# A change to a kernel

A Trainium2 kernel in Tile for eight cores. Each change is traced through the code before it is run; then its result is given, and at the end why.

## The inputs

From the reference program:

~~~python
kernel_name = 'mk_decoder_preln_d1_seqx_r4_683c66'
~~~

The reference program's inputs, by name, type and shape, before any split over the cores:

~~~text
x: bfloat16 [32, 128, 256]
ctx_1024: bfloat16 [32, 128, 256]
L0_attn_Wq: bfloat16 [256, 256]
L0_attn_bq: bfloat16 [256]
L0_attn_Wk: bfloat16 [256, 256]
L0_attn_bk: bfloat16 [256]
L0_attn_Wv: bfloat16 [256, 256]
L0_attn_bv: bfloat16 [256]
L0_attn_Wo: bfloat16 [256, 256]
L0_attn_bo: bfloat16 [256]
L0_xattn_Wq: bfloat16 [256, 256]
L0_xattn_Wk: bfloat16 [256, 256]
L0_xattn_Wv: bfloat16 [256, 256]
L0_ffn_w1_w: bfloat16 [1024, 256]
L0_ffn_w1_s: bfloat16 [1024]
L0_ffn_w2_w: bfloat16 [1024, 256]
L0_ffn_w2_s: bfloat16 [1024]
L0_ffn_h1_w: bfloat16 [1024, 1024]
L0_ffn_h1_s: bfloat16 [1024]
L0_ffn_h2_w: bfloat16 [1024, 1024]
L0_ffn_h2_s: bfloat16 [1024]
L0_ffn_w3_w: bfloat16 [256, 1024]
L0_ffn_w3_s: bfloat16 [256]
~~~

## The kernel

This version passes the check below. Lines that stand in the diff are not repeated here, as marked.

~~~python
from concourse import bass, mybir
F32 = mybir.dt.float32
BF16 = mybir.dt.bfloat16
ACT = mybir.ActivationFunctionType
ALU = mybir.AluOpType
AX = mybir.AxisListType
GROUPS = [list(range(8))]
EIGHT = ("core_a", "core_b", "hbm")
# ... lines 9 to 14 stand in the diff
        "L0_ffn_w1_w": rows,
        "L0_ffn_w2_w": rows,
# ... lines 17 to 24 stand in the diff
    out = outs[0]
    with (
        tc.sbuf_pool(name="const", bufs=1) as cp,
        tc.sbuf_pool(name="work", bufs=2) as wp,
        tc.psum_pool(name="ps", bufs=2) as pp,
# ... lines 30 to 76 stand in the diff
        pool.affine_select(out=band[:], in_=band[:], compare_op=ALU.not_equal, fill=1.0,
                           base=0, pattern=[[-32, 4], [-16, 2], [-1, 16]], channel_multiplier=1)
# ... lines 79 to 128 stand in the diff
        h1a = single([128, 8, 8, 128], BF16, "h1_all")
        h2m = single([128, 8, 128], BF16, "h2_mine")
# ... lines 131 to 154 stand in the diff
                (h2a[:].rearrange("p r a b -> p r (a b)"), h2m[:].rearrange("p a b -> p (a b)")),
                (w3a[:].rearrange("p r a b -> p r (a b)"), w3m[:].rearrange("p a b -> p (a b)")),
            ]
            with tc.collective(replica_groups=GROUPS, shared_outs=[d for d, _ in pairs], sems=4) as cc:
                incs = []
                for (d, s), sem in zip(pairs, cc.sems):
# ... lines 161 to 167 stand in the diff
            rs = wp.tile([128, 1], F32, name="rs", bufs=4)
            xn = wp.tile([128, 256], BF16, name="xn", bufs=4)
            dve.bn_stats(out=st[:], in_=src)
# ... lines 171 to 350 stand in the diff
~~~

## The check

Each version is built for the chip and then run in the instruction-level simulator with its race detector on. The run must end, and the outputs must be finite and agree with the reference within bounds. A version can fail by a data race, a semaphore race, a deadlock, NaN or inf, wrong values, a read of memory that it has not written, or a refusal by the build. The simulator fills memory that was never written with NaN and refuses most reads of bytes that still belong to an earlier tile. Tile gives a tile its slot at its first write; tiles of one tag take their slots in the order in which the code first writes them, while other ready work may be reordered; a deadlock over slots is found when the kernel is built.

## Change 1, to the kernel above

~~~diff
--- before.py
+++ after.py
@@ -9,6 +9,7 @@
 NB = 4
 def input_shard_spec():
     rows = (EIGHT, None)
+    vec = (EIGHT,)
     return {
         "x": (EIGHT, None, None),
         "ctx_1024": (EIGHT, None, None),
@@ -17,8 +18,30 @@
         "L0_ffn_h1_w": rows,
         "L0_ffn_h2_w": rows,
         "L0_ffn_w3_w": rows,
-        "L0_ffn_w3_s": (EIGHT,),
+        "L0_ffn_w1_s": vec,
+        "L0_ffn_w2_s": vec,
+        "L0_ffn_h1_s": vec,
+        "L0_ffn_h2_s": vec,
+        "L0_ffn_w3_s": vec,
     }
+def merge(*gens):
+    live = [g if isinstance(g, tuple) else (g, 1) for g in gens]
+    while live:
+        for item in list(live):
+            g, n = item
+            for _ in range(n):
+                try:
+                    next(g)
+                except StopIteration:
+                    live.remove(item)
+                    break
+        yield
+def run(g):
+    for _ in g:
+        pass
+def chain(*gens):
+    for g in gens:
+        yield from g
 def kernel(tc, ins, outs):
     nc = tc.nc
     pe, dve, act, pool, sp = nc.tensor, nc.vector, nc.scalar, nc.gpsimd, nc.sync
@@ -30,47 +53,46 @@
     ):
         def single(shape, dtype, name):
             return cp.tile(shape, dtype, name=name)
-        def bank(name, tag="mm", bufs=2, dtype=F32):
+        def bank(tag, dtype=F32):
             n = 512 if dtype == F32 else 1024
-            return pp.tile([128, n], dtype, name=name, tag=tag, bufs=bufs)
-        x_bf = single([128, NB, 256], BF16, "x_bf")
-        ctx_bf = single([128, NB, 256], BF16, "ctx_bf")
-        wnat = {}
-        sp.dma_start(out=x_bf[:], in_=ins["x"].rearrange("b s d -> s b d"))
-        for n in ("L0_attn_Wq", "L0_attn_Wk", "L0_attn_Wv"):
-            wnat[n] = single([128, 2, 256], BF16, n)
-            act.dma_start(out=wnat[n][:], in_=ins[n].rearrange("(m p) i -> p m i", p=128))
-        vecs = single([36, 128], BF16, "vecs")
-        act.dma_start(out=vecs[0:2, :], in_=ins["L0_attn_bq"].rearrange("(m p) -> m p", p=128))
-        act.dma_start(out=vecs[2:4, :], in_=ins["L0_attn_bk"].rearrange("(m p) -> m p", p=128))
-        for i, n in enumerate(("w1_s", "w2_s", "h1_s", "h2_s")):
-            act.dma_start(out=vecs[4 + 8 * i : 12 + 8 * i, :],
-                          in_=ins["L0_ffn_" + n].rearrange("(m p) -> m p", p=128))
-        bv_bc = single([128, 256], BF16, "bv_bc")
-        bo_bc = single([128, 256], BF16, "bo_bc")
-        sp.dma_start(out=bv_bc[:], in_=ins["L0_attn_bv"][:].unsqueeze(0).broadcast_to([128, 256]))
-        sp.dma_start(out=bo_bc[:], in_=ins["L0_attn_bo"][:].unsqueeze(0).broadcast_to([128, 256]))
-        sp.dma_start(out=ctx_bf[:], in_=ins["ctx_1024"].rearrange("b s d -> s b d"))
-        for n in ("L0_xattn_Wk", "L0_xattn_Wv", "L0_attn_Wo", "L0_xattn_Wq"):
-            wnat[n] = single([128, 2, 256], BF16, n)
-            sp.dma_start(out=wnat[n][:], in_=ins[n].rearrange("(m p) i -> p m i", p=128))
-        w1n = single([128, 256], BF16, "w1n")
-        w2n = single([128, 256], BF16, "w2n")
-        h1n = single([128, 1024], BF16, "h1n")
-        h2n = single([128, 1024], BF16, "h2n")
-        w3n = single([32, 1024], BF16, "w3n")
-        s3 = single([32, 1], BF16, "s3")
-        for t, n in ((w1n, "w1_w"), (w2n, "w2_w"), (h1n, "h1_w"), (h2n, "h2_w"), (w3n, "w3_w")):
-            sp.dma_start(out=t[:], in_=ins["L0_ffn_" + n][:, :])
-        sp.dma_start(out=s3[:], in_=ins["L0_ffn_w3_s"][:].unsqueeze(1))
+            return pp.tile([128, n], dtype, name=tag + "_ps", tag=tag, bufs={"mm": 2, "f": 2, "s": 4}[tag])
+        bias = single([128, 4, 256], BF16, "bias")
+        dve.memset(bias[:], 0.0)
         ident = single([128, 128], BF16, "ident")
         pool.memset(ident[:], 0.0)
         pool.affine_select(out=ident[:], in_=ident[:], compare_op=ALU.not_equal, fill=1.0,
                            base=0, pattern=[[-1, 128]], channel_multiplier=1)
-        causal = single([128, 4, 128], BF16, "causal")
-        pool.memset(causal[:], 1.0)
-        pool.affine_select(out=causal[:], in_=causal[:], compare_op=ALU.is_ge, fill=0.0,
-                           base=0, pattern=[[0, 4], [1, 128]], channel_multiplier=-1)
+        ones = single([128, 128], BF16, "ones")
+        dve.memset(ones[:], 1.0)
+        x_bf = single([128, NB, 256], BF16, "x_bf")
+        ctx_bf = single([128, NB, 256], BF16, "ctx_bf")
+        wnat = {}
+        def load_w(eng, n):
+            wnat[n] = single([128, 2, 256], BF16, n)
+            eng.dma_start(out=wnat[n][:], in_=ins["L0_" + n].rearrange("(m p) i -> p m i", p=128))
+        def load_ffn(eng, n, p):
+            t = single([p, ins["L0_ffn_" + n + "_w"].shape[1]], BF16, n + "n")
+            s = single([p, 1], BF16, n + "s")
+            eng.dma_start(out=t[:], in_=ins["L0_ffn_" + n + "_w"][:, :])
+            eng.dma_start(out=s[:], in_=ins["L0_ffn_" + n + "_s"][:].unsqueeze(1))
+            return t, s
+        sp.dma_start(out=x_bf[:], in_=ins["x"].rearrange("b s d -> s b d"))
+        load_w(act, "attn_Wq")
+        load_w(sp, "attn_Wk")
+        load_w(act, "attn_Wv")
+        for i, n in enumerate(("bq", "bk", "bv", "bo")):
+            (sp, act)[i % 2].dma_start(out=bias[0:1, i, :], in_=ins["L0_attn_" + n][:].unsqueeze(0))
+        sp.dma_start(out=ctx_bf[:], in_=ins["ctx_1024"].rearrange("b s d -> s b d"))
+        load_w(sp, "xattn_Wk")
+        nat = {}
+        nat["w1"] = load_ffn(sp, "w1", 128)
+        nat["w2"] = load_ffn(sp, "w2", 128)
+        load_w(sp, "xattn_Wv")
+        load_w(sp, "attn_Wo")
+        load_w(sp, "xattn_Wq")
+        nat["h1"] = load_ffn(sp, "h1", 128)
+        nat["h2"] = load_ffn(sp, "h2", 128)
+        nat["w3"] = load_ffn(sp, "w3", 32)
         par = single([128, 2], F32, "par")
         band = single([128, 4, 2, 16], F32, "band")
         pool.memset(band[:], 0.0)
@@ -79,50 +101,49 @@
         dve.tensor_reduce(out=par[:], in_=band[:].rearrange("p j a d -> p a j d"), axis=AX.XY, op=ALU.add)
         parq = single([128, 2], F32, "parq")
         dve.tensor_scalar(out=parq[:], in0=par[:], scalar1=0.25, scalar2=None, op0=ALU.mult)
+        halfneg = single([128, 1], F32, "halfneg")
+        pool.memset(halfneg[:], -0.5)
+        causal = single([128, 4, 128], BF16, "causal")
+        pool.memset(causal[:], 1.0)
+        pool.affine_select(out=causal[:], in_=causal[:], compare_op=ALU.is_ge, fill=0.0,
+                           base=0, pattern=[[0, 4], [1, 128]], channel_multiplier=-1)
+        v1 = [single([128, 16, 17], BF16, f"v1_{b}") for b in range(NB)]
+        v2 = [single([128, 16, 17], BF16, f"v2_{b}") for b in range(NB)]
+        for t in v1 + v2:
+            pool.memset(t[:, :, 16:17], 1.0)
         esel = single([128, 4, 128], BF16, "esel")
         pool.memset(esel[:], 0.0)
         for j in range(4):
             pool.affine_select(out=esel[:], in_=esel[:], compare_op=ALU.not_equal, fill=1.0,
                                base=-32 * j, pattern=[[-1, 4], [0, 128]], channel_multiplier=1)
-        halfneg = single([128, 1], F32, "halfneg")
-        pool.memset(halfneg[:], -0.5)
         negm = [single([128, 4, 32], BF16, f"negm{i}") for i in range(2)]
         for t in negm:
             pool.memset(t[:], 0.0)
-        v1 = [single([128, 16, 17], BF16, f"v1_{b}") for b in range(NB)]
-        v2 = [single([128, 16, 17], BF16, f"v2_{b}") for b in range(NB)]
-        for t in v1 + v2:
-            pool.memset(t[:, :, 16:17], 1.0)
-        def transposes(dst, srcs):
-            t = bank("tp", tag="tp", dtype=BF16)
-            w = srcs[0].shape[0]
-            n = len(srcs)
-            for i, s in enumerate(srcs):
-                pe.transpose(t[:, i * w : (i + 1) * w], s, ident[0:w, 0:w])
-            return t[:, 0 : n * w], dst
-        evac_turn = [0]
-        def evac(dst, src):
-            evac_turn[0] += 1
-            if evac_turn[0] % 2:
-                dve.tensor_copy(out=dst, in_=src)
-            else:
-                act.copy(out=dst, in_=src)
-        svec = single([128, 36], F32, "svec")
-        t = bank("tp", tag="tp", dtype=BF16)
-        pe.transpose(t[:, 0:36], vecs[:], ident[0:36, 0:36])
-        dve.tensor_copy(out=svec[:], in_=t[:, 0:36])
+        def a_copy(dst, src):
+            act.copy(out=dst, in_=src)
+        def d_copy(dst, src):
+            dve.tensor_copy(out=dst, in_=src)
         wT = {}
-        def prep(n):
+        def prep(n, copy):
             wT[n] = single([128, 2, 256], BF16, n + "T")
-            nat = wnat[n]
-            t = bank("tp", tag="tp", dtype=BF16)
+            t = bank("mm", BF16)
             for kb in range(2):
                 for mb in range(2):
                     c = kb * 256 + mb * 128
-                    pe.transpose(t[:, c : c + 128], nat[:, mb, kb * 128 : kb * 128 + 128], ident[:])
-            evac(wT[n][:].rearrange("p a b -> p (a b)"), t[:, 0:512])
-        for n in ("L0_attn_Wq", "L0_attn_Wk", "L0_attn_Wv"):
-            prep(n)
+                    pe.transpose(t[:, c : c + 128], wnat[n][:, mb, kb * 128 : kb * 128 + 128], ident[:])
+            copy(wT[n][:].rearrange("p a b -> p (a b)"), t[:, 0:512])
+        def prep_masked(n):
+            wT[n] = single([128, 2, 2, 256], BF16, n + "T")
+            m = single([128, 2, 2, 256], BF16, n + "m")
+            for p in range(2):
+                dve.tensor_scalar(out=m[:, p], in0=wnat[n][:], scalar1=parq[:, p : p + 1], scalar2=None, op0=ALU.mult)
+            t = bank("mm", BF16)
+            for kb in range(2):
+                for p in range(2):
+                    for mb in range(2):
+                        c = (kb * 4 + p * 2 + mb) * 128
+                        pe.transpose(t[:, c : c + 128], m[:, p, mb, kb * 128 : kb * 128 + 128], ident[:])
+            act.copy(out=wT[n][:].rearrange("p a b c -> p (a b c)"), in_=t[:])
         fm = single([128, 2, 2, 128], BF16, "w12_mine")
         fa = single([128, 8, 2, 2, 128], BF16, "w12_all")
         h1m = single([128, 8, 128], BF16, "h1_mine")
@@ -131,24 +152,38 @@
         h2a = single([128, 8, 8, 128], BF16, "h2_all")
         w3m = single([128, 8, 32], BF16, "w3_mine")
         w3a = single([128, 8, 8, 32], BF16, "w3_all")
-        w3s = single([32, 1024], BF16, "w3s")
+        def scaled(n, extra=None):
+            t, s = nat[n]
+            o = single(list(t.shape), BF16, n + "sc")
+            if extra is None:
+                dve.tensor_scalar(out=o[:], in0=t[:], scalar1=s[:], scalar2=None, op0=ALU.mult)
+            else:
+                dve.tensor_scalar(out=o[:], in0=t[:], scalar1=s[:], scalar2=extra, op0=ALU.mult, op1=ALU.mult)
+            return o
         def ffn_prep():
-            t = bank("tp", tag="tp", dtype=BF16)
-            for w, nat in enumerate((w1n, w2n)):
+            srcs = (scaled("w1", 0.5), scaled("w2"))
+            yield
+            t = bank("f", BF16)
+            for w, o in enumerate(srcs):
                 for kb in range(2):
                     c = (w * 2 + kb) * 128
-                    pe.transpose(t[:, c : c + 128], nat[:, kb * 128 : kb * 128 + 128], ident[:])
-            evac(fm[:].rearrange("p a b c -> p (a b c)"), t[:, 0:512])
-            for nat, m in ((h1n, h1m), (h2n, h2m)):
-                t = bank("tp", tag="tp", dtype=BF16)
+                    pe.transpose(t[:, c : c + 128], o[:, kb * 128 : kb * 128 + 128], ident[:])
+            a_copy(fm[:].rearrange("p a b c -> p (a b c)"), t[:, 0:512])
+            yield
+            for n, m in (("h1", h1m), ("h2", h2m)):
+                o = scaled(n)
+                yield
+                t = bank("f", BF16)
                 for kb in range(8):
-                    pe.transpose(t[:, kb * 128 : kb * 128 + 128], nat[:, kb * 128 : kb * 128 + 128], ident[:])
-                evac(m[:].rearrange("p a b -> p (a b)"), t[:])
-            dve.tensor_scalar(out=w3s[:], in0=w3n[:], scalar1=s3[:], scalar2=None, op0=ALU.mult)
-            t = bank("tp", tag="tp", dtype=BF16)
+                    pe.transpose(t[:, kb * 128 : kb * 128 + 128], o[:, kb * 128 : kb * 128 + 128], ident[:])
+                a_copy(m[:].rearrange("p a b -> p (a b)"), t[:])
+                yield
+            o = scaled("w3")
+            yield
+            t = bank("f", BF16)
             for kb in range(8):
-                pe.transpose(t[:, kb * 32 : kb * 32 + 32], w3s[:, kb * 128 : kb * 128 + 128], ident[0:32, 0:32])
-            evac(w3m[:].rearrange("p a b -> p (a b)"), t[:, 0:256])
+                pe.transpose(t[:, kb * 32 : kb * 32 + 32], o[:, kb * 128 : kb * 128 + 128], ident[0:32, 0:32])
+            a_copy(w3m[:].rearrange("p a b -> p (a b)"), t[:, 0:256])
             pairs = [
                 (fa[:].rearrange("p r a b c -> p r (a b c)"), fm[:].rearrange("p a b c -> p (a b c)")),
                 (h1a[:].rearrange("p r a b -> p r (a b)"), h1m[:].rearrange("p a b -> p (a b)")),
@@ -161,7 +196,8 @@
                     incs.append(cc.remote_dma_broadcast_einops(d, s, remote_sem=sem, repeat="R p f -> S p R f"))
                 for (d, s), sem, inc in zip(pairs, cc.sems, incs):
                     cc.wait_inc(sem, inc, acquire=[d])
-        def layernorm(src, name):
+            yield
+        def layernorm(src):
             st = wp.tile([128, 6], F32, name="st", bufs=4)
             mv = wp.tile([128, 2], F32, name="mv", bufs=4)
             ve = wp.tile([128, 1], F32, name="ve", bufs=4)
@@ -171,180 +207,229 @@
             dve.bn_aggr(out=mv[:], in_=st[:])
             dve.tensor_scalar(out=ve[:], in0=mv[:, 1:2], scalar1=1e-5, scalar2=None, op0=ALU.add)
             pool.tensor_tensor(out=rs[:], in0=ve[:], in1=halfneg[:], op=ALU.pow)
+            yield
             dve.tensor_scalar(out=xn[:], in0=src, scalar1=mv[:, 0:1], scalar2=rs[:],
                               op0=ALU.subtract, op1=ALU.mult)
             return xn
-        def flip(src, dst):
-            t = bank("tp", tag="tp", dtype=BF16)
+        def flip(src, dst, copy):
+            t = bank("mm", BF16)
             for kb in range(2):
                 pe.transpose(t[:, kb * 128 : kb * 128 + 128], src[:, kb * 128 : kb * 128 + 128], ident[:])
-            evac(dst, t[:, 0:256])
-        x0 = single([128, NB, 256], F32, "x0")
+            copy(dst, t[:, 0:256])
+        def flat(t):
+            return t.rearrange("p a b -> p (a b)")
+        def heads(t):
+            return t.rearrange("p (h d) -> p h d", h=16)
         x1 = single([128, NB, 256], F32, "x1")
         x2 = single([128, NB, 256], F32, "x2")
-        kTe = single([128, NB, 2, 2, 128], BF16, "kTe")
+        kT = single([128, NB, 2, 2, 128], BF16, "kT")
         x3T = single([128, 2, NB, 128], BF16, "x3T")
-        def tok_major(xT, w):
-            ps = bank("mm")
+        def tok_major(ps, xT, w, bi=None):
             for kb in range(2):
                 pe.matmul(ps[:, 0:256], lhsT=xT[:, kb, :], rhs=wT[w][:, kb, :],
-                          start=(kb == 0), stop=(kb == 1))
-            return ps
-        def chan_major(ps, col, xT, w):
+                          start=(kb == 0), stop=(kb == 1 and bi is None))
+            if bi is not None:
+                pe.matmul(ps[:, 0:256], lhsT=ones[:], rhs=bias[:, bi, :], start=False, stop=True)
+        def chan_major(ps, col, xT, w, bi=None):
             for mb in range(2):
+                dst = ps[:, col + mb * 128 : col + mb * 128 + 128]
                 for kb in range(2):
-                    pe.matmul(ps[:, col + mb * 128 : col + mb * 128 + 128],
-                              lhsT=wT[w][:, kb, mb * 128 : mb * 128 + 128], rhs=xT[:, kb, :],
-                              start=(kb == 0), stop=(kb == 1))
+                    pe.matmul(dst, lhsT=w(kb, mb), rhs=xT[:, kb, :],
+                              start=(kb == 0), stop=(kb == 1 and bi is None))
+                if bi is not None:
+                    pe.matmul(dst, lhsT=bias[:, bi, mb * 128 : mb * 128 + 128], rhs=ones[:], start=False, stop=True)
+        def plain(n):
+            return lambda kb, mb: wT[n][:, kb, mb * 128 : mb * 128 + 128]
         def ctx_side(b):
             cT = wp.tile([128, 2, 128], BF16, name="cT", bufs=2)
-            flip(ctx_bf[:, b, :], cT[:].rearrange("p a b -> p (a b)"))
-            ps = bank("mm")
-            chan_major(ps, 0, cT, "L0_xattn_Wk")
-            src = ps[:, 0:256].rearrange("p (m t) -> p m t", m=2)
-            act.activation(out=kTe[:, b, :, 0, :], in_=src, func=ACT.Copy, scale=parq[:, 0:1])
-            dve.tensor_scalar(out=kTe[:, b, :, 1, :], in0=src, scalar1=parq[:, 1:2], scalar2=None, op0=ALU.mult)
-            ps = tok_major(cT, "L0_xattn_Wv")
-            evac(v2[b][:, :, 0:16], ps[:, 0:256].rearrange("p (h d) -> p h d", h=16))
+            flip(ctx_bf[:, b, :], flat(cT[:]), a_copy)
+            yield
+            ps = bank("mm")
+            for p in range(2):
+                chan_major(ps, p * 256, cT, lambda kb, mb: wT["xattn_Wk"][:, kb, p, mb * 128 : mb * 128 + 128])
+            a_copy(kT[:, b].rearrange("p a b c -> p (a b c)"), ps[:])
+            yield
+            ps = bank("mm")
+            tok_major(ps, cT, "xattn_Wv")
+            a_copy(v2[b][:, :, 0:16], heads(ps[:, 0:256]))
+            yield
         def pv(pt, v):
             ps = bank("mm")
             for h in range(16):
                 blk, j, pr = h // 8, (h % 8) // 2, h % 2
-                pe.matmul(ps[:, h * 17 : h * 17 + 17], lhsT=pt[j][:, (blk * 2 + pr) * 128 : (blk * 2 + pr) * 128 + 128],
+                c = (blk * 2 + pr) * 128
+                pe.matmul(ps[:, h * 17 : h * 17 + 17], lhsT=pt[j][:, c : c + 128],
                           rhs=v[:, h, :], start=True, stop=True)
             return ps[:, 0:272].rearrange("p (h e) -> p h e", e=17)
         def attn1(b):
-            xn = layernorm(x_bf[:, b, :], "ln1")
-            pool.tensor_tensor(out=x0[:, b, :], in0=x_bf[:, b, :], in1=bo_bc[:], op=ALU.add)
-            xT = wp.tile([128, 2, 128], BF16, name="xT", bufs=2)
-            flip(xn, xT[:].rearrange("p a b -> p (a b)"))
-            ps = bank("mm")
-            chan_major(ps, 0, xT, "L0_attn_Wq")
-            chan_major(ps, 256, xT, "L0_attn_Wk")
-            e = wp.tile([128, 4, 128], BF16, name="e", bufs=2)
-            r = wp.tile([128, 4, 128], BF16, name="r", bufs=2)
-            for i in range(4):
-                s = ps[:, i * 128 : i * 128 + 128]
-                act.activation(out=e[:, i, :], in_=s, func=ACT.Exp, bias=svec[:, i : i + 1])
-                dve.tensor_scalar(out=r[:, i, :], in0=s, scalar1=svec[:, i : i + 1], scalar2=0.0,
-                                  op0=ALU.add, op1=ALU.max)
+            xn = yield from layernorm(x_bf[:, b, :])
+            yield
+            xT = wp.tile([128, 2, 128], BF16, name="xT", bufs=4)
+            flip(xn, flat(xT[:]), a_copy)
+            yield
+            ps = bank("mm")
+            chan_major(ps, 0, xT, plain("attn_Wq"), 0)
+            chan_major(ps, 256, xT, plain("attn_Wk"), 1)
+            e = wp.tile([128, 512], BF16, name="e", bufs=2)
+            act.activation(out=e[:], in_=ps[:], func=ACT.Exp)
+            yield
+            e1 = wp.tile([128, 512], BF16, name="e1", bufs=2)
+            dve.tensor_scalar(out=e1[:], in0=e[:], scalar1=1.0, scalar2=None, op0=ALU.min)
             qk = wp.tile([128, 4, 128], BF16, name="qk", bufs=2)
-            dve.scalar_tensor_tensor(out=qk[:], in0=e[:], scalar=1.0, in1=r[:], op0=ALU.min, op1=ALU.add)
+            dve.scalar_tensor_tensor(out=flat(qk[:]), in0=ps[:], scalar=1.0, in1=e1[:], op0=ALU.add, op1=ALU.max)
             qm = wp.tile([128, 2, 2, 128], BF16, name="qm", bufs=2)
             for p in range(2):
                 dve.tensor_scalar(out=qm[:, :, p, :], in0=qk[:, 0:2, :], scalar1=par[:, p : p + 1],
                                   scalar2=None, op0=ALU.mult)
-            psv = tok_major(xT, "L0_attn_Wv")
-            dve.tensor_tensor(out=v1[b][:, :, 0:16], in0=psv[:, 0:256].rearrange("p (h d) -> p h d", h=16),
-                              in1=bv_bc[:].rearrange("p (h d) -> p h d", h=16), op=ALU.add)
-            pts = []
-            sb = [bank(f"s{j}", tag="s", bufs=4) for j in range(4)]
+            psv = bank("mm")
+            tok_major(psv, xT, "attn_Wv", 2)
+            a_copy(v1[b][:, :, 0:16], heads(psv[:, 0:256]))
+            yield
+            sb = [bank("s") for j in range(4)]
             for blk in range(2):
                 for j in range(4):
                     g = slice(32 * j, 32 * j + 32)
                     pe.matmul(sb[j][:, blk * 256 : blk * 256 + 256], lhsT=qk[g, 2 + blk, :],
                               rhs=qm[g, blk, :, :], start=True, stop=True)
+            yield
+            pts = []
             for j in range(4):
-                pt = wp.tile([128, 512], BF16, name="pt", bufs=8)
-                dve.tensor_tensor(out=pt[:], in0=sb[j][:], in1=causal[:].rearrange("p a b -> p (a b)"), op=ALU.mult)
-                pts.append(pt)
+                pt = wp.tile([128, 4, 128], BF16, name="pt", bufs=8)
+                if j % 2 == 0:
+                    dve.tensor_tensor(out=flat(pt[:]), in0=sb[j][:], in1=flat(causal[:]), op=ALU.mult)
+                else:
+                    a_copy(flat(pt[:]), sb[j][:])
+                    pool.affine_select(out=pt[:], in_=pt[:], compare_op=ALU.is_ge, fill=0.0,
+                                       base=0, pattern=[[0, 4], [1, 128]], channel_multiplier=-1)
+                pts.append(flat(pt[:]))
+            yield
+            yield
             o = pv(pts, v1[b])
             den = wp.tile([128, 16, 1], F32, name="den", bufs=2)
             rec = wp.tile([128, 16, 1], F32, name="rec", bufs=2)
             dve.tensor_scalar(out=den[:], in0=o[:, :, 16:17], scalar1=1e-6, scalar2=None, op0=ALU.add)
             dve.reciprocal(out=rec[:], in_=den[:])
             ao = wp.tile([128, 256], BF16, name="ao", bufs=2)
-            dve.tensor_tensor(out=ao[:].rearrange("p (h d) -> p h d", h=16), in0=o[:, :, 0:16],
-                              in1=rec[:].broadcast_to([128, 16, 16]), op=ALU.mult)
+            dve.tensor_tensor(out=heads(ao[:]), in0=o[:, :, 0:16], in1=rec[:].broadcast_to([128, 16, 16]), op=ALU.mult)
+            yield
             aT = wp.tile([128, 2, 128], BF16, name="aT", bufs=2)
-            flip(ao, aT[:].rearrange("p a b -> p (a b)"))
-            ps = tok_major(aT, "L0_attn_Wo")
-            dve.tensor_tensor(out=x1[:, b, :], in0=ps[:, 0:256], in1=x0[:, b, :], op=ALU.add)
+            flip(ao, flat(aT[:]), a_copy)
+            yield
+            ps = bank("mm")
+            tok_major(ps, aT, "attn_Wo", 3)
+            dve.tensor_tensor(out=x1[:, b, :], in0=ps[:, 0:256], in1=x_bf[:, b, :], op=ALU.add)
+            yield
         def attn2(b):
-            xn = layernorm(x1[:, b, :], "ln2")
-            xT = wp.tile([128, 2, 128], BF16, name="xT", bufs=2)
-            flip(xn, xT[:].rearrange("p a b -> p (a b)"))
-            ps = bank("mm")
-            chan_major(ps, 0, xT, "L0_xattn_Wq")
+            xn = yield from layernorm(x1[:, b, :])
+            yield
+            xT = wp.tile([128, 2, 128], BF16, name="xT", bufs=4)
+            flip(xn, flat(xT[:]), a_copy)
+            yield
+            ps = bank("mm")
+            chan_major(ps, 0, xT, plain("xattn_Wq"))
             q = wp.tile([128, 2, 128], BF16, name="q2", bufs=2)
-            evac(q[:].rearrange("p a b -> p (a b)"), ps[:, 0:256])
-            sb = [bank(f"s{j}", tag="s", bufs=4) for j in range(4)]
+            a_copy(flat(q[:]), ps[:, 0:256])
+            yield
+            sb = [bank("s") for j in range(4)]
             for blk in range(2):
                 for j in range(4):
                     g = slice(32 * j, 32 * j + 32)
                     pe.matmul(sb[j][:, blk * 256 : blk * 256 + 256], lhsT=q[g, blk, :],
-                              rhs=kTe[g, b, blk, :, :], start=True, stop=True)
+                              rhs=kT[g, b, :, blk, :], start=True, stop=True)
+            yield
             nm = negm[b % 2]
             for j in range(4):
                 dve.tensor_reduce(out=nm[:, j, 0:4], in_=sb[j][:].rearrange("p (s k) -> p s k", s=4),
                                   axis=AX.X, op=ALU.max, negate=True)
-            t = bank("tp", tag="tp", dtype=BF16)
-            pe.transpose(t[:, 0:128], nm[:].rearrange("p a b -> p (a b)"), ident[:])
+            yield
+            t = bank("mm", BF16)
+            pe.transpose(t[:, 0:128], flat(nm[:]), ident[:])
             nmT = wp.tile([128, 128], BF16, name="nmT", bufs=2)
-            evac(nmT[:], t[:, 0:128])
-            sb = [bank(f"s{j}", tag="s", bufs=4) for j in range(4)]
+            a_copy(nmT[:], t[:, 0:128])
+            yield
+            sb = [bank("s") for j in range(4)]
             for s in range(4):
                 for j in range(4):
                     g = slice(32 * j, 32 * j + 32)
                     dst = sb[j][:, s * 128 : s * 128 + 128]
-                    pe.matmul(dst, lhsT=kTe[g, b, s // 2, s % 2, :], rhs=q[g, s // 2, :], start=True, stop=False)
+                    pe.matmul(dst, lhsT=kT[g, b, s % 2, s // 2, :], rhs=q[g, s // 2, :], start=True, stop=False)
                     pe.matmul(dst, lhsT=esel[g, s, :], rhs=nmT[g, :], start=False, stop=True)
+            yield
             pts = []
             for j in range(4):
-                pt = wp.tile([128, 512], BF16, name="pt", bufs=8)
+                pt = wp.tile([128, 512], BF16, name="pt2", bufs=8)
                 act.activation(out=pt[:], in_=sb[j][:], func=ACT.Exp)
                 pts.append(pt)
+            yield
             o = pv(pts, v2[b])
             rec = wp.tile([128, 16, 1], F32, name="rec", bufs=2)
             dve.reciprocal(out=rec[:], in_=o[:, :, 16:17])
             ao = wp.tile([128, 256], F32, name="ao2", bufs=2)
-            dve.tensor_tensor(out=ao[:].rearrange("p (h d) -> p h d", h=16), in0=o[:, :, 0:16],
-                              in1=rec[:].broadcast_to([128, 16, 16]), op=ALU.mult)
-            pool.tensor_tensor(out=x2[:, b, :], in0=ao[:], in1=x1[:, b, :], op=ALU.add)
-            xn = layernorm(x2[:, b, :], "ln3")
-            flip(xn, x3T[:, :, b, :])
-        for n in ("L0_attn_Wo", "L0_xattn_Wk", "L0_xattn_Wv", "L0_xattn_Wq"):
-            prep(n)
-        for b in range(NB):
-            attn1(b)
-            if b == 0:
-                ffn_prep()
-        for b in range(NB):
-            ctx_side(b)
-            attn2(b)
-        def scale_of(i, mb):
-            return svec[:, 4 + 8 * i + mb : 5 + 8 * i + mb]
-        hA = single([128, 8, 512], BF16, "hA")
-        hB = single([128, 8, 512], BF16, "hB")
-        hC = single([128, 8, 512], BF16, "hC")
-        for mb in range(8):
-            pa, pb = bank("s", tag="s", bufs=4), bank("s", tag="s", bufs=4)
-            for w, ps in ((0, pa), (1, pb)):
-                for kb in range(2):
-                    pe.matmul(ps[:], lhsT=fa[:, mb, w, kb, :], rhs=x3T[:, kb, :, :].rearrange("p a b -> p (a b)"),
-                              start=(kb == 0), stop=(kb == 1))
-            g = wp.tile([128, 512], BF16, name="g", bufs=2)
-            act.activation(out=g[:], in_=pa[:], func=ACT.Silu, scale=scale_of(0, mb))
-            dve.scalar_tensor_tensor(out=hA[:, mb, :], in0=pb[:], scalar=scale_of(1, mb), in1=g[:],
-                                     op0=ALU.mult, op1=ALU.mult)
-        for wa, src, dst, si in ((h1a, hA, hB, 2), (h2a, hB, hC, 3)):
+            dve.tensor_tensor(out=heads(ao[:]), in0=o[:, :, 0:16], in1=rec[:].broadcast_to([128, 16, 16]), op=ALU.mult)
+            dve.tensor_tensor(out=x2[:, b, :], in0=ao[:], in1=x1[:, b, :], op=ALU.add)
+            yield
+            xn = yield from layernorm(x2[:, b, :])
+            yield
+            flip(xn, x3T[:, :, b, :], a_copy)
+            yield
+        y = single([128, NB, 256], BF16, "y")
+        every = [single([128, 8, 256], BF16, f"every{b}") for b in range(NB)]
+        outv = out.rearrange("(r b) s d -> b s r d", r=8)
+        stages = {}
+        def ffn(b0, b1):
+            n = (b1 - b0) * 128
+            hA = single([128, 8, n], BF16, f"hA{b0}")
+            hB = single([128, 8, n], BF16, f"hB{b0}")
+            hC = single([128, 8, n], BF16, f"hC{b0}")
+            xin = [x3T[:, kb, b0:b1, :].rearrange("p a b -> p (a b)") for kb in range(2)]
             for mb in range(8):
-                ps = bank("s", tag="s", bufs=4)
+                ps = bank("f")
+                pu, pw = ps[:, 0:n], ps[:, 256 : 256 + n]
+                for w, dst in enumerate((pu, pw)):
+                    for kb in range(2):
+                        pe.matmul(dst, lhsT=fa[:, mb, w, kb, :], rhs=xin[kb], start=(kb == 0), stop=(kb == 1))
+                g = wp.tile([128, n], F32, name="g", bufs=2)
+                t = wp.tile([128, n], F32, name="t", bufs=2)
+                act.activation(out=g[:], in_=pu, func=ACT.Tanh)
+                dve.scalar_tensor_tensor(out=t[:], in0=g[:], scalar=1.0, in1=pu, op0=ALU.add, op1=ALU.mult)
+                dve.tensor_tensor(out=hA[:, mb, :], in0=pw, in1=t[:], op=ALU.mult)
+                yield
+            for wa, src, dst in ((h1a, hA, hB), (h2a, hB, hC)):
+                for m0 in range(0, 8, 2):
+                    ps = bank("f")
+                    for i in range(2):
+                        for kb in range(8):
+                            pe.matmul(ps[:, i * 256 : i * 256 + n], lhsT=wa[:, m0 + i, kb, :], rhs=src[:, kb, :],
+                                      start=(kb == 0), stop=(kb == 7))
+                    act.activation(out=dst[:, m0 : m0 + 2, :], in_=ps[:].rearrange("p (a n) -> p a n", a=2)[:, :, 0:n],
+                                   func=ACT.Gelu)
+                    yield
+            for b in range(b0, b1):
+                ps = bank("f")
+                c = (b - b0) * 128
                 for kb in range(8):
-                    pe.matmul(ps[:], lhsT=wa[:, mb, kb, :], rhs=src[:, kb, :], start=(kb == 0), stop=(kb == 7))
-                act.activation(out=dst[:, mb, :], in_=ps[:], func=ACT.Gelu, scale=scale_of(si, mb))
-        y = single([128, NB, 256], BF16, "y")
-        for b in range(NB):
-            ps = bank("mm")
-            for kb in range(8):
-                pe.matmul(ps[:, 0:256], lhsT=hC[:, kb, b * 128 : b * 128 + 128], rhs=w3a[:, :, kb, :],
-                          start=(kb == 0), stop=(kb == 7))
-            dve.tensor_tensor(out=y[:, b, :], in0=ps[:, 0:256], in1=x2[:, b, :], op=ALU.add)
-        every = single([128, 8, NB, 256], BF16, "every")
-        ev = every[:].rearrange("p r b d -> p r (b d)")
-        with tc.collective(replica_groups=GROUPS, shared_outs=[ev], sems=1) as cc:
-            inc = cc.remote_dma_broadcast_einops(ev, y[:].rearrange("p b d -> p (b d)"), remote_sem=cc.sems[0],
-                                                 repeat="R p f -> S p R f")
-            cc.wait_inc(cc.sems[0], inc, acquire=[ev])
-        sp.dma_start(out=out.rearrange("(r b) s d -> s (r b) d", r=8),
-                     in_=every[:].rearrange("p r b d -> p (r b) d"))
+                    pe.matmul(ps[:, 0:256], lhsT=hC[:, kb, c : c + 128], rhs=w3a[:, :, kb, :],
+                              start=(kb == 0), stop=(kb == 7))
+                dve.tensor_tensor(out=y[:, b, :], in0=ps[:, 0:256], in1=x2[:, b, :], op=ALU.add)
+                with tc.collective(replica_groups=GROUPS, shared_outs=[every[b][:]], sems=1) as cc:
+                    inc = cc.remote_dma_broadcast_einops(every[b][:], y[:, b, :], remote_sem=cc.sems[0],
+                                                         repeat="R p f -> S p R f")
+                    cc.wait_inc(cc.sems[0], inc, acquire=[every[b][:]])
+                sp.dma_start(out=outv[b], in_=every[b][:])
+                yield
+        prep("attn_Wq", d_copy)
+        prep("attn_Wk", a_copy)
+        prep("attn_Wv", d_copy)
+        def late_prep():
+            prep_masked("xattn_Wk")
+            yield
+            prep("attn_Wo", a_copy)
+            yield
+            prep("xattn_Wv", d_copy)
+            yield
+            prep("xattn_Wq", a_copy)
+            yield
+        run(merge(attn1(0), attn1(1), chain(late_prep(), ctx_side(0), ctx_side(1)), ffn_prep()))
+        run(merge(attn2(0), attn2(1), chain(ctx_side(2), ctx_side(3))))
+        run(merge(chain(merge(attn1(2), attn1(3)), merge(attn2(2), attn2(3))), ffn(0, 2)))
+        run(ffn(2, 4))
~~~

### Trace

1. The diff in order.
- `vec = (EIGHT,)`: all five ffn scale vectors are now sharded, 128 entries per core (w3: 32).
- `merge`, `run`, `chain`: drive generators and fix the order of the code.
- `bank(tag, dtype)`: PSUM tags mm 2, f 2, s 4.
- Loads: `bias` [128,4,256] zeroed, row 0 filled by DMA; `ones`; `load_w`, `load_ffn`; `vecs`, `svec`, `bv_bc`, `bo_bc`, `x0` removed.
- Constants reordered; `prep(n, copy)`, `prep_masked` for Wk; `scaled`; `ffn_prep` as a generator.
- `layernorm`, `ctx_side`, `attn1`, `attn2` as generators; `kT` replaces `kTe`; elu rewritten; half the masks move to `affine_select`.
- `ffn(b0, b1)` on 256 columns, Silu through Tanh; four `every{b}` tiles and four collectives; three merges and a final ffn.

2. Space. PSUM: 2 + 2 + 4 = 8 tiles of 2 KiB, exactly the eight banks. SBUF const, largest parts: h1a and h2a 32 KiB, hA/hB/hC twice 24 KiB, every 16 KiB, fa 8 KiB, weights and copies about 17 KiB, the rest under 45 KiB. About 140 KiB plus a small work pool stays far below the roughly 208 KiB usable.

3. Names in a bufs=1 pool: does a name repeat? `n + "n"`, `n + "s"`, `n + "sc"` give w1n, w1s, w1sc; `n + "T"` gives attn_WqT; masked Wk has xattn_Wkm; `hA{b0}` gives hA0 and hA2; `every{b}` 0..3. No two agree.

4. Biases. `dve.memset(bias[:], 0.0)` fills all partitions before the DMA to `bias[0:1, i, :]`; Tile orders the overlap. In `tok_major`, ones.T @ bias[:, bi, :] sums 128 rows of which only row 0 is nonzero, so each token gets the bias. In `chan_major`, lhsT is bias[:, bi, 128 columns] and rhs is ones: out[channel, token] is the bias. Indices 0 bq, 1 bk, 2 bv, 3 bo match the enumerate. The flags are start at kb 0, none at kb 1, stop on the bias matmul. The next group's start clears the bits of the whole bank, but the previous group is complete and its data remain, as the Trainium skill states on PSUM accumulation.

5. Elu. The old code had min(e,1) + max(x,0). The new one has max(x+1, min(e^x,1)). For x = 2: max(3,1) = 3. For x = -1: max(0, 0.37) = 0.37. Equal, since e^x is at least x+1. `in0=ps[:]` is the only PSUM input; e1 is in SBUF.

6. Masked Wk. `m[:, p]` scales output rows by parq per partition; the channel is mb*128 + partition, so the mask is that of the old evacuation. The factor 0.25 is exact in bf16. Columns (kb*4+p*2+mb)*128 run 0 to 896+128 = 1024, one bf16 bank, and match the flat order of wT [128,2,2,256]. In `ctx_side`, columns p*256+mb*128 match kT[:, b] as (p, m, t). Readers: `kT[g, b, :, blk, :]` gives 256 columns by p; `kT[g, b, s % 2, s // 2, :]` with s = blk*2+p. Consistent. The lambda over p is called in its own trip, so late binding does no harm.

7. Scores. sb[j] is written only by row group 32j, so the row tiles of one set of four never share a bank. `pv` reads c = (blk*2+pr)*128, in the order of qm. For odd j, `affine_select` keeps query - key >= 0 on pt [128,4,128], the same predicate as `causal`. It works in SBUF after the ACT copy, so GpSimd meets no PSUM.

8. Written before read in code order? `attn1` reads attn_Wo in its eleventh trip; `late_prep` makes it in round 2. masked Wk is made in round 1, xattn_Wv in round 3, and ctx_side(0) starts after round 4. The first merge ends with ctx 0, 1 and all weights done, so attn2(0), attn2(1) find kT and v2. ctx 2, 3 run in the second merge, ahead of attn2(2), attn2(3). ffn(0,2) reads x3T bands 0 and 1, x2 and fa, all produced by then.

9. Slots, mm with two. Across a yield only attn1's `ps` stays live, for qk. Round 4: ps of batch 0 takes one slot, ps of batch 1 the other, then late_prep's bank must wait. Does the release of ps0 need that later bank? Its readers are exp, then e1 and qk; those need e, e1 and qk slots (two each, two batches live) and no mm tile. ps0 frees, late_prep proceeds, psv follows. No cycle. Every other mm tile is read in its own step.

10. Slots, s with four. attn1(0) holds four; attn1(1)'s four wait in the same round. The first set is released by multiplies and copies into pt, eight slots for 2*4 tiles. In attn2 the first set of batch 0 is freed by reduces into the fixed `negm`, then batch 1's set goes in; batch 0's second set needs only reduce1. pt2 has eight. The wait on a later-coded reader is legal because that reader is otherwise ready work. xn, xT, st, mv, ve, rs have four for two live; ao, aT, q2, nmT, cT have two for two at most. In the third merge, `chain` puts attn2(2), attn2(3) after attn1, so the counts hold. Tag f belongs to one generator at a time, each bank consumed in its step.

11. FFN. w1 carries 0.5: u = x/2, and (tanh u + 1)*u = silu(x). hA = pw*t. Each DVE instruction takes one PSUM input (pu, then pw). Scaling rows per core before the transpose equals scaling output channels. `scalar1=s[:]` in bf16 beside the immediate 0.5 is legal: the Trainium skill says a pointer scalar is read at its own dtype and immediates are fp32. Gelu reads [128,2,256] into dst[:, m0:m0+2, :]; the last trip m0 = 6 ends at 8. hC columns c = 0 and 128 stay inside n = 256.

12. Collectives. `every[b][:]` is [128,8,256] and y[:, b, :] [128,256], fitting "R p f -> S p R f" as in the weight exchange. Each has its own destination tile and is first written by that broadcast; `wait_inc(..., acquire=[every[b][:]])` precedes the output DMA. outv[b] is (s, r, d), matching the tile; the four DMAs cover disjoint batches. Could a semaphore be recycled between successive collectives and meet early increments? The handshake is inside `tc.collective`, which is not printed, so this stays open as a residual risk. All cores run the same order, so no cross-core cycle appears.

13. Weighing. No certain fault turned up. The riskiest new access is the remote write into every[b] while attention of batches 2 and 3 still runs; `cc.wait_inc(cc.sems[0], inc, acquire=[every[b][:]])` with a separate tile per batch closes it for the data. The second risk, slots under merging, closes by step 9's independent readers. The forecast is a pass.

Verdict before the run: it passes the check (chance of passing: 77 in 100).

### Result

The version passed the check.

## Why change 1 passed

A near version read memory that it had not written, or went out of bounds:

~~~text
concourse.bass_interp.WorkerFailure: Worker process crashed during simulation: 1 (exit code 1), 2 (exit code 1), 3 (exit code 1), 6 (exit code 1), 7 (exit code 1), 8 (exit code 1)
Worker 1 raised RuntimeError: Attempt to read data for sbuf tensor kT_212 (id: 54) accessed memory that's uninitialized
(The other workers' errors are in this exception's `raised`, and on stderr.)
~~~

From that version to this one:

~~~diff
--- before.py
+++ after.py
@@ -430,9 +430,6 @@
             prep("xattn_Wq", a_copy)
             yield
-        lp = late_prep()
-        fp = ffn_prep()
-        a0, a1 = attn1(0), attn1(1)
-        run(merge(a0, a1, lp, fp))
-        run(merge(attn2(0), attn2(1), chain(ctx_side(0), ctx_side(1), ctx_side(2), ctx_side(3))))
+        run(merge(attn1(0), attn1(1), chain(late_prep(), ctx_side(0), ctx_side(1)), ffn_prep()))
+        run(merge(attn2(0), attn2(1), chain(ctx_side(2), ctx_side(3))))
         run(merge(chain(merge(attn1(2), attn1(3)), merge(attn2(2), attn2(3))), ffn(0, 2)))
         run(ffn(2, 4))
~~~

The easiest place to break is the order in which the generators emit code: a read of `kT` must come after its write in the code, because Tile takes dependencies from the order in which instructions are traced. `merge` advances its generators in the order listed, one step per round.

In the near version `attn2(0)` and `attn2(1)` stood before `chain(ctx_side(0), ctx_side(1), ctx_side(2), ctx_side(3))`. `attn2` reaches its first score matmuls, `rhs=kT[g, b, :, blk, :]`, in round 5: two rounds of layernorm, one flip, one query projection. Each `ctx_side` takes three rounds and writes `kT[:, b]` in its second. Batch 0 is written in round 2 and is safe; batch 1 is written in round 5, after `attn2(1)` has been advanced in that round. The message names `kT_212` as uninitialized and gives no index; by this count batch 1 is the only batch read before its write in the code.

Here `chain(late_prep(), ctx_side(0), ctx_side(1))` sits in the first `run`. `late_prep` takes rounds 1 to 4, so the two context sides take rounds 5 to 10, and `run` exhausts the merge before any `attn2` starts. `ctx_side(2)` and `ctx_side(3)` are exhausted in the second `run`, ahead of `attn2(2)` and `attn2(3)`. The rule comes from the code, and the message agrees.

On a chip. No chip run of this version is shown, and a pass in the simulator leaves that open.

The trace in hindsight. The forecast was right. Step 8 decided it: "The first merge ends with ctx 0, 1 and all weights done" closes the fault that the near version shows. Step 13 instead named the remote write into `every[b]` as the riskiest access.

Step 2 is false in "the rest under 45 KiB": the remaining const tiles add up to about 53 KiB, so the total is about 150 KiB, not "About 140 KiB". The work pool is not small either: its tiles times their `bufs` come to about 39 KiB, `pt` and `pt2` alone 16 KiB. Together that is about 189 KiB, which fits in the roughly 208 KiB usable but is not "far below" it. Step 9 is false in "Its readers are exp, then e1 and qk": `e1` reads `e`; `ps` is read by the exp and by the `qk` instruction.

Step 12 left semaphore reuse between collectives open, on unprinted code; the pass settles it for this run in the simulator only. The slot questions of steps 9 and 10 are settled for the build.

To carry over. When generators are merged round by round, count the round in which each one writes and reads a shared buffer, and in a tied round check the order of the merge's arguments, or see that an earlier `run` has exhausted the writer.
